# A change to a kernel

A Trainium2 kernel in raw Bass. Each change is traced through the code before it is run; then its result is given, and at the end why.

## The inputs

The reference program's inputs, by name, type and shape:

~~~text
L0_attn_hidden_states: float32 [8, 256, 512]
L0_attn_qkv_w: float32 [12288, 512]
L0_attn_out_w: float32 [512, 4096]
L0_attn_gate_w: float32 [4096, 512]
L0_attn_norm_w: float32 [4096]
L0_ffn_router_w: float32 [512, 16]
L0_ffn_router_b: float32 [16]
L0_ffn_router_bias: float32 [16]
L0_ffn_ew1: float32 [16, 512, 128]
L0_ffn_eb1: float32 [16, 128]
L0_ffn_ew2: float32 [16, 512, 128]
L0_ffn_eb2: float32 [16, 128]
L0_ffn_ew3: float32 [16, 128, 512]
L0_ffn_eb3: float32 [16, 512]
L0_ffn_sw1: float32 [512, 256]
L0_ffn_sb1: float32 [256]
L0_ffn_sw2: float32 [512, 256]
L0_ffn_sb2: float32 [256]
L0_ffn_sw3: float32 [256, 512]
L0_ffn_sb3: float32 [512]
L1_attn_Wqkv: float32 [512, 384]
L1_attn_bqkv: float32 [384]
L1_attn_Wo: float32 [128, 512]
L1_attn_bo: float32 [512]
L1_ffn_A: float32 [64, 16, 512]
L1_ffn_B: float32 [64, 512, 16]
L1_ffn_Wr: float32 [64, 512]
~~~

## The kernel

This version passes the check below. Parts that the changes do not touch are left out, as marked.

~~~python
from contextlib import ExitStack
import numpy as np
import concourse.bass as bass
from concourse import mybir
F32 = mybir.dt.float32
F32R = mybir.dt.float32r
I32 = mybir.dt.int32
ALU = mybir.AluOpType
ACT = mybir.ActivationFunctionType
AX_X = mybir.AxisListType.X
P = 128
B, S, D = 8, 256, 512
T = B * S
NT = T // P
KC = D // P
GT = 512
NG = T // GT
TPG = GT // P
EPS = 1e-5
H, DH, BLOCK = 32, 128, 32
NP_ = H // 2
SEC = KC * P
NSEC = 6
WCOLS = NSEC * SEC + 2 * SEC
OCOLS = 2 * D
FILLS = 8
MC = S + P
E, INTER, GROUPS = 16, 128, 4
NE = E + 2
XCOLS = 3 * SEC + 2
# ... lines 31 to 39 stand in the diff
C_TRI, C_ONES, C_EARLY, C_THR, C_TILE = 0, P, 2 * P, 2 * P + E * E, 2 * P + E * E + NTHR
C_ALL = C_TILE + NTILES
class Chain:
    def __init__(self, eng, sem):
        self.eng, self.sem, self.n = eng, sem, 0
    def link(self, ins):
        self.n += 1
        ins.then_inc(self.sem, 1)
        self.eng.wait_ge(self.sem, self.n)
# ... lines 49 to 55 left out
def normalise_and_route(nc, acc, x_ready, xh, xl, ident, loads, xn_dram, dma_xn, split, rwh, rwl, r_lo, logits):
    name = "ln0"
    with ExitStack() as ctx:
        def sem(n):
            return ctx.enter_context(nc.semaphore(f"{name}_{n}"))
# ... lines 61 to 66 left out
        v_chain, v_var, a_root, v_xn, pe_xt, a_hi, v_lo, pe_route, v_route = (
            sem(n) for n in ("v_chain", "v_var", "a_root", "v_xn", "pe_xt", "a_hi", "v_lo", "pe_route", "v_route"))
        block = ctx.enter_context(nc.Block())
        @block.sync
        def _(sp):
            loads(sp)
            for g in range(NG):
                sp.wait_ge(v_xn, g + 1)
                for t in range(g * TPG, (g + 1) * TPG):
                    sp.dma_start(xn_dram[t * P:(t + 1) * P, :], acc[:, t, :]).then_inc(dma_xn, 16)
        block.gpsimd(split)
        @block.vector
        def _(v):
            c = Chain(v, v_chain)
            def normalise(g):
# ... lines 82 to 88 left out
                v.tensor_scalar(var[:, g, :], mv[:, g, :, 1], EPS, None, ALU.add).then_inc(v_var, 1)
# ... lines 90 to 93 left out
                ins.then_inc(v_xn, 1)
            def low(g):
                for k in range(KC):
                    n = g * KC + k
                    v.wait_ge(a_hi, n + 1)
                    v.tensor_tensor(xl[:, k, g * GT:(g + 1) * GT], ps[n % 8][:],
                                    xh[:, k, g * GT:(g + 1) * GT].bitcast(F32), ALU.subtract).then_inc(v_lo, 1)
# ... lines 101 to 108 left out
        def _(a):
            def roots(g):
                a.wait_ge(v_var, g + 1)
                a.activation(root[:, g, :], var[:, g, :], ACT.Sqrt).then_inc(a_root, 1)
            roots(0)
            for g in range(NG):
                if g + 1 < NG:
                    roots(g + 1)
                for k in range(KC):
                    a.wait_ge(pe_xt, g * KC + k + 1)
                    a.copy(xh[:, k, g * GT:(g + 1) * GT], ps[(g * KC + k) % 8][:]).then_inc(a_hi, 1)
        @block.tensor
        def _(pe):
            for g in range(NG):
                pe.wait_ge(v_xn, g + 1)
# ... lines 124 to 133 left out
            for t in range(NT):
                m = slice(t * P, (t + 1) * P)
                parts = [(xh[:, k, m], xl[:, k, m], rwh[:, k, :], rwl[:, k, :]) for k in range(KC)]
                ins = three_passes(pe, ps[0][:, t * E:(t + 1) * E], parts, True, True)
            ins.then_inc(pe_route, 1)
def three_passes(pe, out, parts, start, stop):
    n = len(parts)
    for i, (wh, wl, mh, ml) in enumerate(parts):
        pe.matmul(out, wh, mh, start=start and i == 0, stop=False)
        pe.matmul(out, wh, ml, start=False, stop=False)
# ... lines 144 to 150 stand in the diff
    token_slots = [nc.dram_tensor(f"token_slots{i}", (SLOTS, 1), I32, kind="Internal").ap() for i in range(TABLES)]
    y_slots = nc.dram_tensor("y_slots", (SLOTS, D), F32, kind="Internal").ap()
    with ExitStack() as top:
        ident = top.enter_context(nc.sbuf_tensor("ident", [P, P], F32))
        acc = top.enter_context(nc.sbuf_tensor("acc", [P, NT, D], F32))
        slot_of = top.enter_context(nc.sbuf_tensor("slot_of", [P, CHOSEN, NT], I32))
        gate_of = top.enter_context(nc.sbuf_tensor("gate_of", [P, CHOSEN, NT], F32))
        expert_of = top.enter_context(nc.sbuf_tensor("expert_of", [P, NTILES], I32))
        token_at = top.enter_context(nc.sbuf_tensor("token_at", [P, SLOTS // P], I32))
        table_in = top.enter_context(nc.semaphore("token_table_in"))
        with ExitStack() as ctx:
            attention_and_shared(nc, ctx, x_tiles, xn_dram, token_slots, w_pairs, o_pairs, decay, norm_w, router_w,
# ... lines 163 to 172 stand in the diff
    def sb(name, shape, dt=F32):
        return ctx.enter_context(nc.sbuf_tensor(name, shape, dt))
    def sem(name):
        return ctx.enter_context(nc.semaphore(name))
    xh = sb("xh", [P, KC, T], F32R)
    xl = sb("xl", [P, KC, T], F32R)
    sqacc = sb("sqacc", [P, T])
    logits = sb("logits", [P, NT * E])
    wh = sb("wh", [P, WCOLS], F32R)
    wl = sb("wl", [P, WCOLS], F32R)
    oh = sb("oh", [P, OCOLS], F32R)
    ol = sb("ol", [P, OCOLS], F32R)
# ... lines 185 to 194 left out
    vt = sb("vt", [P, TPG, 2 * DH])
# ... lines 196 to 200 left out
    s_x = [sem(f"dma_x{g}") for g in range(NG)]
    s_c = sem("dma_consts")
    dma_w, dma_o, dma_d = sem("dma_w"), sem("dma_o"), sem("dma_d")
    w_hi, w_lo, o_hi, o_lo = sem("w_hi"), sem("w_lo"), sem("o_hi"), sem("o_lo")
    nw_ready, dma_rw, r_hi, r_lo, dma_xn = (sem(n) for n in ("nw_ready", "dma_rw", "r_hi", "r_lo", "dma_xn"))
    rwh = yh[0][:, 0:KC * E].rearrange("p (k e) -> p k e", k=KC)
    rwl = yl[0][:, 0:KC * E].rearrange("p (k e) -> p k e", k=KC)
    dma_z, dma_side, dma_sh, v_side, v_shift, a_exp = (
        sem(n) for n in ("dma_z", "dma_side", "dma_sh", "v_side", "v_shift", "a_exp"))
# ... lines 210 to 219 left out
    def load_first(sp):
        sp.dma_start(ident[:], ident_in).then_inc(s_c, 16)
        sp.dma_start(nw[:], norm_w).then_inc(s_c, 16)
        for g in range(NG):
            for t in range(TPG):
                sp.dma_start(acc[:, g * TPG + t, :], x_tiles[g * TPG + t]).then_inc(s_x[g], 16)
        sp.dma_start(yf[0][:, 0:KC * E], router_w).then_inc(dma_rw, 16)
        load_pair(sp, 0)
    def split_first(pool):
# ... lines 229 to 233 left out
        pool.tensor_tensor(yl[0][:, 0:KC * E], yf[0][:, 0:KC * E], yh[0][:, 0:KC * E].bitcast(F32),
                           ALU.subtract).then_inc(r_lo, 1)
        pool.wait_ge(dma_w, 16)
        for j in range(FILLS):
# ... lines 238 to 240 left out
            pool.tensor_tensor(wl[:, c], wraw[:, c], wh[:, c].bitcast(F32), ALU.subtract).then_inc(w_lo, 1)
        pool.wait_ge(dma_o, 16)
        for j in range(2):
            c = slice(j * D, (j + 1) * D)
            pool.tensor_copy(oh[:, c], oraw[:, c]).then_inc(o_hi, 1)
            pool.wait_ge(o_hi, j + 1)
            pool.tensor_tensor(ol[:, c], oraw[:, c], oh[:, c].bitcast(F32), ALU.subtract).then_inc(o_lo, 1)
# ... lines 248 to 253 left out
    with ExitStack() as inner:
        def ps(name):
            return inner.enter_context(nc.psum_tensor(name, [P, GT], F32))
# ... lines 257 to 260 left out
        pe_proj, pe_s, pe_av, pe_out = sem("pe_proj"), sem("pe_s"), sem("pe_av"), sem("pe_out")
        a_ev, a_sq, a_yh = sem("a_ev"), sem("a_sq"), sem("a_yh")
        v_dec, v_mask, v_y, v_yl, v_acc, p_zero, p_sq = (
            sem(n) for n in ("v_dec", "v_mask", "v_y", "v_yl", "v_acc", "p_zero", "p_sq"))
# ... lines 265 to 274 left out
        def _(sp):
            sp.dma_start(tok_ids[:], token_ids).then_inc(dma_z, 16)
            for table in token_slots:
                cells = table.rearrange("(c n) o -> c (n o)", c=P // 8)
                sp.dma_start(cells, zeros.rearrange("(c n) -> c n", c=P // 8)).then_inc(dma_z, 16)
# ... lines 280 to 289 left out
            sp.dma_start(sbias[:], shared_b).then_inc(dma_side, 16)
            sp.wait_ge(w_lo, NP_ * FILLS)
            sp.dma_start(wraw[:, WCOLS - 4 * SEC:], shared_w).then_inc(dma_sh, 16)
            sp.wait_ge(o_lo, NP_ * 2)
            sp.dma_start(oraw[:], shared_o).then_inc(dma_sh, 16)
        @block.tensor
        def _(pe):
            def project_head(pn, gn, fill, j):
# ... lines 298 to 306 left out
                three_passes(pe, pj[j % 2][:], parts, True, True).then_inc(pe_proj, 1)
# ... lines 308 to 333 left out
            def project_out(p, g, u):
# ... lines 335 to 337 left out
                for t in range(TPG):
# ... lines 339 to 343 left out
                    three_passes(pe, op[t % 2][:], parts, True, True).then_inc(pe_out, 1)
# ... lines 345 to 361 left out
        def _(a):
            dst = [qT[:, 0, :], kT[:, 0, :], gT[:, 0, :], qT[:, 1, :], kT[:, 1, :], gT[:, 1, :],
# ... lines 364 to 378 left out
            def split_high(pn, j):
                a.wait_ge(dma_w, pn * 16 + 16)
                a.copy(wh[:, section(j)], wraw[:, section(j)]).then_inc(w_hi, 1)
            def run(p, g, attend, project, more):
                u = p * NG + g
                split = more and g == 2
# ... lines 385 to 398 left out
                if more and g == NG - 1:
                    a.wait_ge(dma_o, p * 16 + 32)
                    a.wait_ge(pe_out, u * TPG + TPG)
                    for h in range(2):
                        a.copy(oh[:, h * D:(h + 1) * D], oraw[:, h * D:(h + 1) * D]).then_inc(o_hi, 1)
            all_steps(a, run)
        @block.vector
        def _(v):
            def decays(p):
                v.wait_ge(dma_d, p * 16 + 16)
                v.tensor_copy(dcur[:], draw[:])
                v.tensor_copy(nwcur[:], nw[:, bass.ds(p * 2, 2)]).then_inc(v_dec, 1)
# ... lines 411 to 418 left out
            def y_low(u, h):
                v.wait_ge(a_yh, u * 2 + h + 1)
                v.scalar_tensor_tensor(yl[h][:], yf[h][:], nwcur[:, h:h + 1], yh[h][:].bitcast(F32),
                                       ALU.mult, ALU.subtract).then_inc(v_yl, 1)
# ... lines 423 to 445 left out
        def _(pool):
            pool.wait_ge(dma_xn, 16 * NT)
            pool.memset(acc[:], 0.0).then_inc(p_zero, 1)
# ... lines 449 to 456 left out
            def split_low(pn, j):
                pool.wait_ge(w_hi, pn * FILLS + j + 1)
                c = section(j)
                pool.tensor_tensor(wl[:, c], wraw[:, c], wh[:, c].bitcast(F32), ALU.subtract).then_inc(w_lo, 1)
            def run(p, g, attend, project, more):
# ... lines 462 to 469 left out
                if more and g == NG - 1:
                    for h in range(2):
                        pool.wait_ge(o_hi, p * 2 + 3 + h)
                        c = slice(h * D, (h + 1) * D)
                        pool.tensor_tensor(ol[:, c], oraw[:, c], oh[:, c].bitcast(F32),
                                           ALU.subtract).then_inc(o_lo, 1)
# ... lines 476 to 480 left out
class Routing:
# ... lines 482 to 508 left out
    def choose(self, v, g):
        over_e = [P, NT, E]
        if g == 0:
# ... lines 512 to 516 left out
            v.tensor_tensor(self.lg, self.lg, self.red.unsqueeze(2).to_broadcast(over_e),
                            ALU.subtract).then_inc(self.v_shift, 1)
# ... lines 519 to 538 left out
    def place_slots(self, v, prefix, totals, slot_of, ready):
# ... lines 540 to 565 left out
        for i, m in enumerate((self.m0, self.m1)):
# ... lines 567 to 572 left out
            v.tensor_copy(slot_of[:, i, :], s).then_inc(ready, 1)
# ... lines 574 to 590 left out
def shared_expert(nc, outer, x_tiles, token_slots, b3, router, wraw, oraw, sbias, consts, wh, wl, oh, ol, xh, xl, dcur,
                  qT, kT, gT, yf, yh, yl, sq, acc, sqacc, ident, tok_ids, dma_sh, dma_z, slot_of, gate_of, expert_of,
                  token_at, table_in):
    def sem(name):
        return outer.enter_context(nc.semaphore(name))
# ... lines 596 to 599 left out
    q = {n: sem(n) for n in names}
    ids_out = [sem(f"ids_out{k}") for k in range(TABLES)]
    parts = [dcur[:, k // 2, (k % 2) * P:(k % 2) * P + SLOTS // P].bitcast(I32) for k in range(TABLES)]
    XB = 4
    x_in = [sem(f"x_in{i}") for i in range(XB)]
# ... lines 605 to 614 left out
    def _(sp):
        sp.dma_start(b3s, b3).then_inc(q["dma_b3"], 16)
# ... lines 617 to 621 left out
    def _(pool):
# ... lines 623 to 630 left out
        for k in range(TABLES):
            pool.wait_ge(ids_out[k], 16 * NT * CHOSEN // TABLES)
# ... lines 633 to 637 left out
        pool.tensor_tensor(token_at[:], parts[0], parts[2], ALU.add).then_inc(table_in, 1)
    @block.tensor
    def _(pe):
        def inner_fill(g, j):
# ... lines 642 to 650 left out
            three_passes(pe, fills[j][:], terms, True, True).then_inc(q["pe_fill"], 1)
# ... lines 652 to 671 left out
        for g in range(NG):
# ... lines 673 to 679 left out
            for t in range(TPG):
# ... lines 681 to 687 left out
                three_passes(pe, op[n % 2][:], parts, False, True).then_inc(q["pe_out2"], 1)
    @block.scalar
    def _(a):
        a.wait_ge(dma_sh, 32)
        for j in range(4):
            c = slice(j * SEC, (j + 1) * SEC)
            a.copy(wh[:, c], sraw[:, c]).then_inc(q["sh_hi"], 1)
        for h in range(2):
            c = slice(h * D, (h + 1) * D)
            a.copy(oh[:, c], oraw[:, c]).then_inc(q["so_hi"], 1)
# ... lines 698 to 702 left out
        def high(g, h):
# ... lines 704 to 706 left out
            a.copy(yh[h][:], yf[h][:]).then_inc(q["a_yh2"], 1)
        a.wait_ge(q["v_var2"], 1)
        a.activation(root, mean, ACT.Sqrt).then_inc(q["a_root2"], 1)
        for g in range(NG):
            for h in range(2):
                half(g, h)
            if g == 1:
                a.wait_ge(q["pe_sums"], 1)
                for i in range(NG):
                    a.wait_ge(q["pe_gt"], i + 1)
                    a.copy(gate_t[:, i * GT:(i + 1) * GT], misc[i % 2][0:E + 1, :]).then_inc(q["a_gt"], 1)
# ... lines 718 to 720 left out
    def _(v):
        for j in range(4):
            v.wait_ge(q["sh_hi"], j + 1)
            c = slice(j * SEC, (j + 1) * SEC)
            v.tensor_tensor(wl[:, c], sraw[:, c], wh[:, c].bitcast(F32), ALU.subtract).then_inc(q["sh_lo"], 1)
# ... lines 726 to 736 left out
        def low(g, h):
            v.wait_ge(q["a_yh2"], 2 * g + h + 1)
            v.tensor_tensor(yl[h][:], yf[h][:], yh[h][:].bitcast(F32), ALU.subtract).then_inc(q["v_yl2"], 1)
        for g in range(NG):
            for h in range(2):
                product(g, h)
            if g == 0:
                router.gates_and_experts(v, gate_of, expert_of, gates, q["v_gates"])
                for h in range(2):
                    v.wait_ge(q["so_hi"], h + 1)
                    cc = slice(h * D, (h + 1) * D)
                    v.tensor_tensor(ol[:, cc], oraw[:, cc], oh[:, cc].bitcast(F32), ALU.subtract).then_inc(q["so_lo"], 1)
                rsqrt(v, q["a_root2"], 1, router.chain, mean, root, rs)
            for h in range(2):
                low(g, h)
            tiles = range(g * TPG, (g + 1) * TPG)
            for t in tiles:
                v.wait_ge(x_in[t % XB], 16 * (t // XB + 1))
                v.scalar_tensor_tensor(acc[:, t, :], acc[:, t, :], rs[:, t:t + 1], xbuf[t % XB], ALU.mult,
                                       ALU.add).then_inc(q["v_res"], 1)
            for t in tiles:
# ... lines 758 to 764 stand in the diff
        return [sb(f"{name}{i}", shape, dt) for i in range(2)]
    def sem(name):
        return ctx.enter_context(nc.semaphore("e_" + name))
    W12 = 2 * SEC + 2
    raw12, raw3 = pair("eraw12", [P, W12]), pair("eraw3", [P, SEC])
    xin, cur = pair("exin", [P, 2, D]), pair("ecur", [P, 2], I32)
    eh, el, bias = pair("eh", [P, 3 * SEC], F32R), pair("el", [P, 3 * SEC], F32R), pair("ebias", [P, 2])
    xth, xtl = pair("exth", [P, KC, SLOT_T], F32R), pair("extl", [P, KC, SLOT_T], F32R)
# ... lines 773 to 782 stand in the diff
    y_tiles = y_slots.rearrange("(p i s) d -> i p s d", p=P, s=2)
    block = ctx.enter_context(nc.Block())
    def w(j):
        return slice(j * SEC, (j + 1) * SEC)
    def all_steps(eng, run):
        for r in (-1, 0):
            for b in range(2):
                run(r, b)
# ... lines 791 to 803 stand in the diff
    @block.sync
    def _(sp):
        def expert(i):
            return sp.value_load(expert_of[0:1, bass.ds(i, 1)], min_val=0, max_val=E - 1)
        def load12(i, b):
            e = expert(i)
            wait(sp, v_lo, i * 2 - 2)
            sp.dma_start(raw12[b][:], ex[e, :, 0:W12]).then_inc(dma_w[b], 16)
        def load3(i, b):
# ... lines 813 to 821 stand in the diff
                load12(i, n)
# ... lines 823 to 828 stand in the diff
                sp.wait_ge(v_y, i + 1)
# ... lines 830 to 836 stand in the diff
            is_tile, i, half, n = tile(r, b, 2)
            if not is_tile:
                return
            pe.wait_ge(dma_x[n], half * 32 + 32)
            for h in range(2):
                wait(pe, v_xl, i * 2 - 3 + h)
                for k in range(2):
# ... lines 844 to 847 left out
        def inner(r, b):
            is_tile, i, _, n = tile(r, b, 1)
            if not is_tile:
                return
            pe.wait_ge(v_xl, i * 2 + 2)
            wait(pe, v_hf, i - 1)
# ... lines 854 to 861 left out
        def outputs(r, b):
            is_tile, i, _, n = tile(r, b, 0)
# ... lines 864 to 867 left out
            for s in range(2):
                wait(pe, (a_y, v_y)[s], i)
# ... lines 870 to 878 left out
    def _(a):
        def run(r, b):
            is_tile, i, half, n = tile(r, b, 2)
            if is_tile:
                wait(a, pe_h, i - 1)
                for h in range(2):
                    a.wait_ge(pe_xt, i * 2 + h + 1)
                    a.copy(xth[n][:, 2 * h:2 * h + 2, :], xt[n][h][:]).then_inc(a_xh, 1)
            is_3, i3, half3, n3 = tile(r, b, 1)
            if is_3:
                wait(a, pe_o, i3 * 2 - 2)
                a.wait_ge(dma_w3[n3], half3 * 16 + 16)
                a.copy(eh[n3][:, w(2)], raw3[n3][:]).then_inc(a_hi3, 1)
            if is_tile:
# ... lines 893 to 898 stand in the diff
                a.activation(s1[n3][:], hp[n3][:, 0, :], ACT.Silu, bias=bias[n3][:, 0:1]).then_inc(a_s, 1)
                a.wait_ge(v_hf, i3 + 1)
                a.copy(hh[n3][:], hf[n3][:]).then_inc(a_hh, 1)
            is_tile, i, half, n = tile(r, b, 0)
            if is_tile:
                a.wait_ge(pe_o, i * 2 + 1)
                wait(a, dma_y[n], half * 16)
                a.copy(yb[n][:, 0, :], op[0][:]).then_inc(a_y, 1)
        all_steps(a, run)
    @block.vector
    def _(v):
        def run(r, b):
            is_tile, i, half, n = tile(r, b, 2)
            if is_tile:
                for h in range(2):
                    v.wait_ge(a_xh, i * 2 + h + 1)
                    v.tensor_tensor(xtl[n][:, 2 * h:2 * h + 2, :], xt[n][h][:], xth[n][:, 2 * h:2 * h + 2, :].bitcast(F32),
                                    ALU.subtract).then_inc(v_xl, 1)
                for j in range(2):
                    v.wait_ge(a_hi, i * 2 + j + 1)
                    if j == 0:
                        wait(v, v_hf, i - 1)
                        v.tensor_copy(bias[n][:], raw12[n][:, 2 * SEC:W12])
                    v.tensor_tensor(el[n][:, w(j)], raw12[n][:, w(j)], eh[n][:, w(j)].bitcast(F32),
                                    ALU.subtract).then_inc(v_lo, 1)
            is_tile, i, half, n = tile(r, b, 1)
            if is_tile:
                v.wait_ge(a_s, i + 1)
                wait(v, v_hl, i - 1)
# ... lines 928 to 930 left out
                v.tensor_tensor(hl[n][:], hf[n][:], hh[n][:].bitcast(F32), ALU.subtract).then_inc(v_hl, 1)
            is_tile, i, half, n = tile(r, b, 0)
            if is_tile:
                v.wait_ge(pe_o, i * 2 + 2)
                wait(v, dma_y[n], half * 16)
# ... lines 936 to 938 left out
    def _(pool):
        def indices(i, n):
            pool.wait_ge(table_in, 1)
            pool.tensor_copy(cur[n][:], token_at[:, bass.ds(i * 2, 2)]).then_inc(p_cur, 1)
            pool.wait_ge(p_cur, i + 1)
        def gather(n):
            for s in range(2):
                pool.indirect_dma_start(xin[n][:, s, :], None, xn_dram,
                                        bass.IndirectOffsetOnAxis(ap=cur[n][:, s:s + 1], axis=0)).then_inc(dma_x[n], 16)
# ... lines 948 to 950 left out
        def run(r, b):
            is_tile, i, half, n = tile(r, b, 4)
            if is_tile:
                wait(pool, dma_x[n], half * 32)
                indices(i, n)
                pool.wait_ge(pe_xt, i * 2 - 2)
            is_3, i3, _, n3 = tile(r, b, 1)
            if is_3:
                pool.wait_ge(a_hi3, i3 + 1)
                pool.tensor_tensor(el[n3][:, w(2)], raw3[n3][:], eh[n3][:, w(2)].bitcast(F32),
# ... lines 961 to 996 stand in the diff
        var = isb("l1_var", [P, TPG])
        root = isb("l1_root", [P, TPG])
        rstd = isb("l1_rstd", [P, TPG])
        qkv = isb("l1_qkv", [P, 3, GT])
        vt = isb("l1_v", [P, TPG, DH])
        pr = isb("l1_p", [P, TPG, S])
        pt = [isb(f"l1_pt{i}", [P, 2 * S]) for i in range(2)]
        mx = isb("l1_mx", [P, TPG])
        sm = isb("l1_sum", [P, TPG])
        oh = isb("l1_oh", [P, GT], F32R)
        ol = isb("l1_ol", [P, GT], F32R)
# ... lines 1008 to 1015 left out
        gs = isb("l1_gs", [P, GT])
        hf = isb("l1_hf", [P, GT])
        hh = [isb(f"l1_hh{i}", [P, GT], F32R) for i in range(2)]
        hl = [isb(f"l1_hl{i}", [P, GT], F32R) for i in range(2)]
        ob = [inner.enter_context(nc.psum_tensor(f"l1_ob{i}", [P, D], F32)) for i in range(TPG)]
        hb = [inner.enter_context(nc.psum_tensor(f"l1_hb{i}", [P, GT], F32)) for i in range(2)]
        mb = [inner.enter_context(nc.psum_tensor(f"l1_mb{i}", [P, GT], F32)) for i in range(2)]
# ... lines 1023 to 1044 stand in the diff
            if g < NG:
                events += [("gates", g, 0), ("attend", g, 0)]
        h_fill, h_taken, m_fill, m_taken = {}, [], {}, []
        for what, g, i in events:
# ... lines 1049 to 1055 stand in the diff
                                "probs": (q["a_pt"], 2 * g + i + 1), "attend": (q["v_ol"], g + 1),
                                "mix": (q["a_ge"], NR * g + i + 1), "xt": (q["v_xl"], KC * g + i + 1)}[what])
        @block.tensor
        def _(pe):
            def fill(banks, fills, taken, key):
                n = fills[key]
                if n >= 2:
                    pe.wait_ge(*taken[n - 2])
                return banks[n % 2]
            def outputs(g, i):
                pe.wait_ge(q["v_hl"], NR * g + i + 1)
                c = slice(i * D, (i + 1) * D)
                for t in range(TPG):
                    m = slice(t * P, (t + 1) * P)
                    ins = three_passes(pe, ob[t][:], [(hh[i % 2][:, m], hl[i % 2][:, m], wb[0][:, c], wb[1][:, c])],
                                       False, i == NR - 1)
# ... lines 1072 to 1084 stand in the diff
                        c = slice(i * SEC + k * P, i * SEC + (k + 1) * P)
                        parts.append((wq[0][:, c], wq[1][:, c], xh[g % 2][:, k, :], xl[g % 2][:, k, :]))
                    three_passes(pe, bank[:], parts, True, True).then_inc(q["pe_h"], 1)
                    continue
# ... lines 1089 to 1096 stand in the diff
                                  wr[1][:, k * K1:(k + 1) * K1]) for k in range(KC)]
                        ins = three_passes(pe, bank[:, t * K1:(t + 1) * K1], parts, True, True)
                elif what == "xt":
                    if i == 0:
                        pe.wait_ge(q["v_xn"], g + 1)
                    for t in range(TPG):
                        ins = pe.transpose(bank[:, t * P:(t + 1) * P], stage[:, t, i * P:(i + 1) * P], ident[:])
                elif what == "vt":
# ... lines 1105 to 1115 left out
                elif what == "probs":
                    pe.wait_ge(q["v_prob"], 2 * g + i + 1)
                    for kt in range(2):
                        for t in range(2):
                            ins = pe.transpose(bank[:, kt * S + t * P:kt * S + (t + 1) * P],
                                               pr[:, 2 * i + t, kt * P:(kt + 1) * P], ident[:])
                elif what == "attend":
                    pe.wait_ge(q["a_pt"], 2 * g + 2)
                    for b in range(2):
                        for kt in range(2):
                            ins = pe.matmul(bank[:, b * S:(b + 1) * S], vt[:, 2 * b + kt, :],
                                            pt[b][:, kt * S:(kt + 1) * S], start=kt == 0, stop=kt == 1)
# ... lines 1128 to 1143 stand in the diff
                        parts.append((wa[0][:, c], wa[1][:, c], xh[g % 2][:, k, :], xl[g % 2][:, k, :]))
                    three_passes(pe, bank[:], parts, True, True).then_inc(q["pe_h"], 1)
# ... lines 1146 to 1151 stand in the diff
                ins.then_inc(q["pe_m"], 1)
                if what == "mix" and i:
                    outputs(g, i - 1)
                if what == "mix" and i == NR - 1:
                    outputs(g, i)
# ... lines 1157 to 1163 stand in the diff
                    a.activation(root[:], var[:], ACT.Sqrt).then_inc(q["a_root"], 1)
                    continue
                if what == "qkv":
                    n = h_fill[what, g, i]
                    if g == i == 0:
                        a.wait_ge(dma_c, 32)
                    a.wait_ge(q["pe_h"], n + 1)
                    if g:
                        a.wait_ge(q["pe_m"], m_fill["attend", g - 1, 0] + 1)
                    a.activation(qkv[:, i, :], hb[n % 2][:], ACT.Identity, bias=bq[:, i:i + 1]).then_inc(q["a_qkv"], 1)
# ... lines 1174 to 1191 left out
                if what == "xt":
                    a.copy(xh[g % 2][:, i, :], bank[:]).then_inc(q["a_xh"], 1)
                elif what == "vt":
                    a.copy(vt[:].rearrange("p t d -> p (t d)"), bank[:]).then_inc(q["a_vt"], 1)
                elif what == "gates":
                    a.copy(gh[:], bank[0:K1, :]).then_inc(q["a_gh"], 1)
                elif what == "probs":
                    a.copy(pt[i][:], bank[:]).then_inc(q["a_pt"], 1)
                elif what == "attend":
                    a.copy(oh[:], bank[:]).then_inc(q["a_oh"], 1)
                elif what == "mix":
                    a.copy(gs[:], bank[:]).then_inc(q["a_ge"], 1)
                    a.wait_ge(q["v_hf"], NR * g + i + 1)
                    a.copy(hh[i % 2][:], hf[:]).then_inc(q["a_hh"], 1)
        @block.vector
# ... lines 1207 to 1221 stand in the diff
                    tiles = range(g * TPG, (g + 1) * TPG)
                    v.wait_ge(q["v_comb"], 2 * TPG * (g + 1))
                    for t in tiles:
                        ins = v.bn_stats(stat[:, t % TPG, :], acc[:, t, :])
                    c.link(ins)
                    for t in range(TPG):
                        ins = v.bn_aggr(mv[:, t, :], stat[:, t, :])
                    c.link(ins)
                    v.tensor_scalar(var[:], mv[:, :, 1], EPS, None, ALU.add).then_inc(q["v_var"], 1)
                    v.wait_ge(q["v_var"], g + 1)
# ... lines 1232 to 1235 left out
                    ins.then_inc(q["v_xn"], 1)
# ... lines 1237 to 1239 left out
                if what == "route":
                    v.wait_ge(q["pe_m"], n + 1)
                    v.tensor_copy(sr[:].rearrange("p t k -> p (t k)"), bank[:, 0:TPG * K1]).then_inc(q["v_r"], 1)
# ... lines 1243 to 1275 left out
                elif what == "xt":
                    v.wait_ge(q["a_xh"], KC * g + i + 1)
                    v.tensor_tensor(xl[g % 2][:, i, :], bank[:], xh[g % 2][:, i, :].bitcast(F32),
                                    ALU.subtract).then_inc(q["v_xl"], 1)
                elif what == "gates":
                    v.wait_ge(q["a_gh"], g + 1)
                    v.tensor_tensor(gl[:], bank[0:K1, :], gh[:].bitcast(F32),
                                    ALU.subtract).then_inc(q["v_gl"], 1)
                elif what == "attend":
                    v.wait_ge(q["a_oh"], g + 1)
                    v.tensor_tensor(ol[:], bank[:], oh[:].bitcast(F32), ALU.subtract).then_inc(q["v_ol"], 1)
                elif what == "mix":
                    h = h_fill[what, g, i]
                    v.wait_ge(q["pe_h"], h + 1)
                    v.wait_ge(q["a_ge"], NR * g + i + 1)
                    if NR * g + i:
                        v.wait_ge(q["v_hl"], NR * g + i)
                    v.tensor_tensor(hf[:], hb[h % 2][:], gs[:], ALU.mult).then_inc(q["v_hf"], 1)
                    v.wait_ge(q["a_hh"], NR * g + i + 1)
                    v.tensor_tensor(hl[i % 2][:], hf[:], hh[i % 2][:].bitcast(F32),
                                    ALU.subtract).then_inc(q["v_hl"], 1)
                    if i == NR - 1:
                        for t in range(TPG):
                            tile = acc[:, g * TPG + t, :]
                            v.wait_ge(q["pe_out"], g * TPG + t + 1)
                            v.wait_ge(q["p_bo"], g * TPG + t + 1)
# ... lines 1302 to 1333 stand in the diff
                    if t % TPG == 0:
                        pool.wait_ge(q["v_xn"], g + 1)
                    pool.tensor_tensor(acc[:, t, :], acc[:, t, :], bo[:], ALU.add).then_inc(q["p_bo"], 1)
                if g + 1 < NG:
                    gather(g + 1, 0)
                    gather(g + 1, 1)
        @block.sync
# ... lines 1341 to 1351 stand in the diff
            sp.wait_ge(q["dma_out"], 16 * NT)
def decay_tables():
    slope = (1.0 / 2.0 ** (8.0 / H)) ** (np.arange(H) + 1.0) * (1.0 - 1.0 / (31 + 1e-5) + 1e-5)
    n_m = np.arange(S)[None, :] - np.arange(P)[:, None]
    d = np.where(n_m >= 0, np.exp(-slope[:, None, None] * np.maximum(n_m, 0)), 0.0).astype(np.float32)
    d = np.concatenate([d, d[:, :, :P]], 2)
    return np.ascontiguousarray(d.reshape(NP_, 2, P, MC).transpose(0, 2, 1, 3))
def route_consts():
    def rows(x):
# ... lines 1361 to 1365 left out
def chunks(w):
    return w.reshape(KC, P, -1).transpose(1, 0, 2)
def layouts(a):
    qkv = a["L0_attn_qkv_w"].reshape(H, 3, DH, KC, P).transpose(0, 1, 4, 3, 2)
# ... lines 1370 to 1375 left out
    ex = np.concatenate([first(a["L0_ffn_ew1"]), first(a["L0_ffn_ew2"])] + biases + [a["L0_ffn_ew3"]], 2)
    halves = [a[n].reshape(KC, P, 2, INTER).transpose(2, 1, 0, 3).reshape(2, P, SEC) for n in ("L0_ffn_sw1", "L0_ffn_sw2")]
    wqkv = a["L1_attn_Wqkv"].reshape(KC, P, 3, DH).transpose(1, 2, 0, 3).reshape(P, 3 * SEC)
    wa = a["L1_ffn_A"].reshape(NR, P, KC, P).transpose(3, 0, 2, 1).reshape(P, NR * SEC)
    wb = a["L1_ffn_B"].transpose(0, 2, 1).reshape(NR, P, D).transpose(1, 0, 2).reshape(P, NR * D)
    return {
# ... lines 1382 to 1386 left out
        "router_w": chunks(a["L0_ffn_router_w"]).reshape(P, KC * E),
        "router_rows": np.concatenate([a["L0_ffn_router_b"], a["L0_ffn_router_bias"]]),
        "route_consts": route_consts(),
        "zeros": np.zeros(SLOTS, np.int32),
        "token_ids": np.arange(T, dtype=np.int32).reshape(NT, P).T,
        "shared_w": np.concatenate([halves[0][0], halves[1][0], halves[0][1], halves[1][1]], 1),
        "shared_o": a["L0_ffn_sw3"].reshape(2, INTER, D).transpose(1, 0, 2).reshape(P, OCOLS),
# ... lines 1394 to 1406 stand in the diff
def kernel(**inputs):
    import concourse.bacc as bacc
    from concourse.bass_utils import run_bass_kernel_spmd
    nc = bacc.Bacc("TRN2", target_bir_lowering=False, num_devices=1)
    arrays, aps = {}, {}
    for name, a in layouts({k: np.asarray(v) for k, v in inputs.items()}).items():
        a = np.ascontiguousarray(a)
# ... lines 1414 to 1418 left out
~~~

## The check

Each version is built for the chip and then run in the instruction-level simulator with its race detector on. The run must end, and the outputs must be finite and agree with the reference within bounds. A version can fail by a data race, a semaphore race, a deadlock, NaN or inf, wrong values, a read of memory that it has not written, or a refusal by the build. The simulator fills memory that was never written with NaN and refuses most reads of bytes that still belong to an earlier tile.

## Change 1, to the kernel above

~~~diff
--- before.py
+++ after.py
@@ -31,9 +31,17 @@
 K1, RANK, TOPK = 64, 16, 16
 NR = K1 * RANK // P
 NEG = -3.0e38
+L_R = 3 * SEC
+L_O = L_R + KC * K1
+L_A = L_O + D
+L_B = L_A + NR * SEC
+L_USED = L_B + NR * D
+PIECE = 384
+PIECES = -(-L_USED // PIECE)
+L_ALL = PIECES * PIECE
 SLOT_T = 256
 CHOSEN = 2
-NTILES = -(-(CHOSEN * T + E * (SLOT_T - 1)) // SLOT_T)
+NTILES = E + (CHOSEN * T - E) // SLOT_T
 SLOTS = NTILES * SLOT_T
 TABLES = 4
 NTHR = T // SLOT_T
@@ -144,7 +152,7 @@
         ins = pe.matmul(out, wl, mh, start=False, stop=stop and i == n - 1)
     return ins
 def two_layers(nc, x, w_pairs, o_pairs, decay, norm_w, router_w, router_rows, route_consts, token_ids, zeros, shared_w,
-               shared_o, shared_b, ex, b3, w_qkv, b_qkv, w_o, b_o, w_r, w_a, w_b, sel, ident_in, out):
+               shared_o, shared_b, ex, b3, l1_w, b_qkv, b_o, sel, ident_in, out):
     x_tiles = x.rearrange("b (s p) d -> (b s) p d", p=P)
     out_tiles = out.rearrange("b (s p) d -> (b s) p d", p=P)
     xn_dram = nc.dram_tensor("xn_rows", (T, D), F32, kind="Internal").ap()
@@ -163,10 +171,11 @@
                                  router_rows, route_consts, token_ids, zeros, shared_w, shared_o, shared_b, b3, ident_in,
                                  ident, acc, slot_of, gate_of, expert_of, token_at, table_in)
         with ExitStack() as ctx:
-            routed_experts(nc, ctx, ex, xn_dram, y_slots, ident, expert_of, token_at, table_in)
-        with ExitStack() as ctx:
-            layer_one(nc, ctx, w_qkv, b_qkv, w_o, b_o, w_r, w_a, w_b, sel, ident, acc, slot_of, gate_of, y_slots,
-                      out_tiles)
+            w1h = ctx.enter_context(nc.sbuf_tensor("l1_wh", [P, L_ALL], F32R))
+            w1l = ctx.enter_context(nc.sbuf_tensor("l1_wl", [P, L_ALL], F32R))
+            with ExitStack() as inner:
+                routed_experts(nc, inner, ex, l1_w, xn_dram, y_slots, ident, expert_of, token_at, table_in, w1h, w1l)
+            layer_one(nc, ctx, w1h, w1l, b_qkv, b_o, sel, ident, acc, slot_of, gate_of, y_slots, out_tiles)
 def attention_and_shared(nc, ctx, x_tiles, xn_dram, token_slots, w_pairs, o_pairs, decay, norm_w, router_w,
                          router_rows, route_consts, token_ids, zeros, shared_w, shared_o, shared_b, b3, ident_in,
                          ident, acc, slot_of, gate_of, expert_of, token_at, table_in):
@@ -758,7 +767,7 @@
                 v.wait_ge(q["v_res"], t + 1)
                 v.wait_ge(q["pe_out2"], t + 1)
                 v.tensor_tensor(acc[:, t, :], op[t % 2][:], acc[:, t, :], ALU.add).then_inc(q["v_acc2"], 1)
-def routed_experts(nc, ctx, ex, xn_dram, y_slots, ident, expert_of, token_at, table_in):
+def routed_experts(nc, ctx, ex, l1_w, xn_dram, y_slots, ident, expert_of, token_at, table_in, w1h, w1l):
     def sb(name, shape, dt=F32):
         return ctx.enter_context(nc.sbuf_tensor(name, shape, dt))
     def pair(name, shape, dt=F32):
@@ -773,10 +782,13 @@
     s1, hf = pair("es", [P, SLOT_T]), pair("ehf", [P, SLOT_T])
     hh, hl = pair("ehh", [P, SLOT_T], F32R), pair("ehl", [P, SLOT_T], F32R)
     yb = pair("ey", [P, 2, D])
+    l1raw = pair("l1_raw", [P, PIECE])
     xt = [[ctx.enter_context(nc.psum_tensor(f"ext{i}{j}", [P, 2, SLOT_T], F32)) for j in range(2)] for i in range(2)]
     hp = [ctx.enter_context(nc.psum_tensor(f"ehp{i}", [P, 2, SLOT_T], F32)) for i in range(2)]
     op = [ctx.enter_context(nc.psum_tensor(f"eop{i}", [P, D], F32)) for i in range(2)]
-    dma_w, dma_w3, dma_x, dma_y = ([sem(f"{n}{i}") for i in range(2)] for n in ("dma_w", "dma_w3", "dma_x", "dma_y"))
+    dma_w, dma_w3, dma_x, dma_y, dma_l1 = ([sem(f"{n}{i}") for i in range(2)]
+                                           for n in ("dma_w", "dma_w3", "dma_x", "dma_y", "dma_l1"))
+    a_l1, p_l1 = sem("a_l1"), sem("p_l1")
     pe_xt, pe_h, pe_o, a_hi, a_hi3, a_xh, a_s, a_hh, a_y, v_lo, v_xl, v_hf, v_hl, v_y, p_lo3, p_cur = (
         sem(n) for n in ("pe_xt", "pe_h", "pe_o", "a_hi", "a_hi3", "a_xh", "a_s", "a_hh", "a_y", "v_lo", "v_xl",
                          "v_hf", "v_hl", "v_y", "p_lo3", "p_cur"))
@@ -791,13 +803,13 @@
         with eng.Fori(1, NTILES // 2 - 2) as r:
             for b in range(2):
                 run(r, b)
-        for r in (NTILES // 2 - 2, NTILES // 2 - 1):
+        for r in range(NTILES // 2 - 2, (NTILES + 1) // 2):
             for b in range(2):
                 run(r, b)
-    def tile(r, b, ahead):
+    def tile(r, b, ahead, n=NTILES):
         r, b = r + (b + ahead) // 2, (b + ahead) % 2
         i = r * 2 + b
-        return not isinstance(i, int) or 0 <= i < NTILES, i, r, b
+        return not isinstance(i, int) or 0 <= i < n, i, r, b
     def wait(eng, sem_, n):
         if not isinstance(n, int) or n > 0:
             eng.wait_ge(sem_, n)
@@ -813,9 +825,12 @@
             e = expert(i)
             wait(sp, p_lo3, i - 1)
             sp.dma_start(raw3[b][:], ex[e, :, W12:W12 + SEC]).then_inc(dma_w3[b], 16)
+        def load_piece(i, b):
+            wait(sp, p_l1, i - 1)
+            sp.dma_start(l1raw[b][:], l1_w[:, bass.ds(i * PIECE, PIECE)]).then_inc(dma_l1[b], 16)
         load12(0, 0)
+        load3(0, 0)
         load12(1, 1)
-        load3(0, 0)
         def run(r, b):
             is_tile, i, _, n = tile(r, b, 4)
             if is_tile:
@@ -823,6 +838,9 @@
             is_tile, i, _, n = tile(r, b, 3)
             if is_tile:
                 load3(i, n)
+            is_piece, i, _, n = tile(r, b, 2, PIECES)
+            if is_piece:
+                load_piece(i, n)
             is_tile, i, _, n = tile(r, b, 0)
             if is_tile:
                 sp.wait_ge(a_y, i + 1)
@@ -830,7 +848,7 @@
                 sp.dma_start(y_tiles[i], yb[n][:]).then_inc(dma_y[n], 16)
         all_steps(sp, run)
         for b in range(2):
-            sp.wait_ge(dma_y[b], 16 * NTILES // 2)
+            sp.wait_ge(dma_y[b], 16 * ((NTILES + 1 - b) // 2))
     @block.tensor
     def _(pe):
         def rows_transposed(r, b):
@@ -893,6 +911,10 @@
                 a.wait_ge(dma_w[n], half * 16 + 16)
                 for j in range(2):
                     a.copy(eh[n][:, w(j)], raw12[n][:, w(j)]).then_inc(a_hi, 1)
+            is_piece, k, half_k, nk = tile(r, b, 0, PIECES)
+            if is_piece:
+                a.wait_ge(dma_l1[nk], half_k * 16 + 16)
+                a.copy(w1h[:, bass.ds(k * PIECE, PIECE)], l1raw[nk][:]).then_inc(a_l1, 1)
             if is_3:
                 a.wait_ge(pe_h, i3 + 1)
                 wait(a, v_hf, i3 - 1)
@@ -961,36 +983,29 @@
                                    ALU.subtract).then_inc(p_lo3, 1)
             if is_tile:
                 gather(n)
+            is_piece, k, _, nk = tile(r, b, 0, PIECES)
+            if is_piece:
+                c = bass.ds(k * PIECE, PIECE)
+                pool.wait_ge(a_l1, k + 1)
+                pool.tensor_tensor(w1l[:, c], l1raw[nk][:], w1h[:, c].bitcast(F32), ALU.subtract).then_inc(p_l1, 1)
         all_steps(pool, run)
-def layer_one(nc, ctx, w_qkv, b_qkv, w_o, b_o, w_r, w_a, w_b, sel_in, ident, acc, slot_of, gate_of, y_slots, out_tiles):
+def layer_one(nc, ctx, w1h, w1l, b_qkv, b_o, sel_in, ident, acc, slot_of, gate_of, y_slots, out_tiles):
     def sb(name, shape, dt=F32):
         return ctx.enter_context(nc.sbuf_tensor(name, shape, dt))
     def sem(name):
         return ctx.enter_context(nc.semaphore(name))
-    QK = 3 * SEC
-    RAWS = 3
-    wq = [sb("l1_wqh", [P, QK], F32R), sb("l1_wql", [P, QK], F32R)]
-    wo = [sb("l1_woh", [P, D], F32R), sb("l1_wol", [P, D], F32R)]
-    wr = [sb("l1_wrh", [P, KC * K1], F32R), sb("l1_wrl", [P, KC * K1], F32R)]
-    wa = [sb("l1_wah", [P, NR * KC * P], F32R), sb("l1_wal", [P, NR * KC * P], F32R)]
-    wb = [sb("l1_wbh", [P, NR * D], F32R), sb("l1_wbl", [P, NR * D], F32R)]
+    wq, wr, wo, wa, wb = ((w1h[:, a:b], w1l[:, a:b])
+                          for a, b in ((0, L_R), (L_R, L_O), (L_O, L_A), (L_A, L_B), (L_B, L_USED)))
     sel = sb("l1_sel", [K1, NR * P], F32R)
     bq = sb("l1_bq", [P, 3])
     bo = sb("l1_bo", [P, D])
     xh = [sb(f"x1h{i}", [P, KC, GT], F32R) for i in range(2)]
     xl = [sb(f"x1l{i}", [P, KC, GT], F32R) for i in range(2)]
     dma_c = sem("l1_dma_c")
-    dma_s = [sem(f"l1_dma_s{i}") for i in range(RAWS)]
-    s_hi, s_lo, s_bo = sem("l1_hi"), sem("l1_lo"), sem("l1_bo_added")
-    pieces = [(w_qkv, wq, j * SEC, SEC) for j in range(3)] + [(w_r, wr, 0, KC * K1), (w_o, wo, 0, D)]
-    n_sel = NR * P // D
-    pieces += [(sel_in, None, j * D, D) for j in range(n_sel)]
-    for j in range(NR):
-        pieces += [(w_a, wa, j * SEC, SEC), (w_b, wb, j * D, D)]
+    s_sel = sem("l1_sel_ready")
     with ExitStack() as inner:
         def isb(name, shape, dt=F32):
             return inner.enter_context(nc.sbuf_tensor(name, shape, dt))
-        raw = [isb(f"l1_raw{i}", [P, D]) for i in range(RAWS)]
         stage = isb("l1_stage", [P, TPG, D])
         stat = isb("l1_stat", [P, TPG, 6])
         mv = isb("l1_mv", [P, TPG, 2])
@@ -1023,22 +1038,28 @@
         SCALE = float(np.float32(1.0) / np.sqrt(np.float32(DH)))
         names = ("pe_h", "pe_m", "pe_out", "a_qkv", "a_vt", "a_exp", "a_rexp", "a_gh", "a_pt", "a_oh", "a_ge", "a_hh",
                  "v_chain", "v_r", "v_nm", "v_max", "v_prob", "v_g", "v_gl", "v_ol", "v_hf", "v_hl", "v_fin",
-                 "v_var", "a_root", "v_xn", "a_xh", "v_xl", "p_bo", "dma_y", "v_comb", "dma_out")
+                 "v_var", "a_root", "v_xn", "a_xh", "v_xl", "p_bo", "v_comb", "dma_out")
         q = {n: sem(f"l1_{n}") for n in names}
+        dma_y, dma_sel = [sem(f"l1_dma_y{t}") for t in range(TPG)], sem("l1_dma_sel")
+        sel_raw = [gs[0:K1, :], hf[0:K1, :]]
+        def rows_of(g, i, t):
+            if g == 0 and i:
+                return pt[t - 2][:] if t >= 2 else pr[:, 2 * t:2 * t + 2, :].rearrange("p a s -> p (a s)")
+            return stage[:, t, :]
         block = inner.enter_context(nc.Block())
-        def combine(g):
-            return [("gather", g, 0), ("combine", g, 0), ("gather", g, 1), ("combine", g, 1), ("norm", g, 0)]
-        events = combine(0) + [("xt", 0, k) for k in range(KC)]
+        events = [("combine", 0, 0), ("combine", 0, 1), ("norm", 0, 0)] + [("xt", 0, k) for k in range(KC)]
         for g in range(NG + 1):
             mix = [("mix", g - 1, j) for j in range(NR)] if g else []
             if g < NG:
                 events += [("qkv", g, 0), ("qkv", g, 1), ("qkv", g, 2), ("route", g, 0), ("vt", g, 0),
                            ("score", g, 0), ("score", g, 1)]
+            if g + 1 < NG:
+                events += [("combine", g + 1, 0)]
             events += mix[:NR // 2]
             if g < NG:
                 events += [("probs", g, 0), ("probs", g, 1)]
             if g + 1 < NG:
-                events += combine(g + 1)
+                events += [("combine", g + 1, 1), ("norm", g + 1, 0)]
             events += mix[NR // 2:]
             if g + 1 < NG:
                 events += [("xt", g + 1, k) for k in range(KC)]
@@ -1049,7 +1070,7 @@
             if what in ("qkv", "mix"):
                 h_fill[what, g, i] = len(h_taken)
                 h_taken.append((q["a_qkv"], 3 * g + i + 1) if what == "qkv" else (q["v_hf"], NR * g + i + 1))
-            if what not in ("qkv", "norm", "gather", "combine"):
+            if what not in ("qkv", "norm", "combine"):
                 m_fill[what, g, i] = len(m_taken)
                 m_taken.append({"route": (q["v_r"], g + 1), "vt": (q["a_vt"], g + 1),
                                 "score": (q["a_exp"], 2 * g + i + 1), "gates": (q["v_gl"], g + 1),
@@ -1072,13 +1093,11 @@
                     if i == NR - 1:
                         ins.then_inc(q["pe_out"], 1)
             for what, g, i in events:
-                if what in ("gather", "combine", "norm"):
+                if what in ("combine", "norm"):
                     continue
                 if what == "qkv":
                     if i == 0:
                         pe.wait_ge(q["v_xl"], KC * (g + 1))
-                    if g == 0:
-                        pe.wait_ge(s_lo, i + 1)
                     bank = fill(hb, h_fill, h_taken, (what, g, i))
                     parts = []
                     for k in range(KC):
@@ -1089,8 +1108,6 @@
                 if what != "mix":
                     bank = fill(mb, m_fill, m_taken, (what, g, i))
                 if what == "route":
-                    if g == 0:
-                        pe.wait_ge(s_lo, 4)
                     for t in range(TPG):
                         tok = slice(t * P, (t + 1) * P)
                         parts = [(xh[g % 2][:, k, tok], xl[g % 2][:, k, tok], wr[0][:, k * K1:(k + 1) * K1],
@@ -1128,16 +1145,12 @@
                 elif what == "mix":
                     if i == 0:
                         pe.wait_ge(q["v_ol"], g + 1)
-                        if g == 0:
-                            pe.wait_ge(s_lo, 5)
                         for t in range(TPG):
                             if g:
                                 pe.wait_ge(q["v_fin"], TPG * (g - 1) + t + 1)
                             tt = slice(t * P, (t + 1) * P)
-                            three_passes(pe, ob[t][:], [(oh[:, tt], ol[:, tt], wo[0][:], wo[1][:])], True, False)
+                            three_passes(pe, ob[t][:], [(oh[:, tt], ol[:, tt], wo[0], wo[1])], True, False)
                     bank = fill(hb, h_fill, h_taken, (what, g, i))
-                    if g == 0:
-                        pe.wait_ge(s_lo, 5 + n_sel + 2 * i + 2)
                     parts = []
                     for k in range(KC):
                         c = slice(i * SEC + k * P, i * SEC + (k + 1) * P)
@@ -1146,6 +1159,7 @@
                     bank = fill(mb, m_fill, m_taken, (what, g, i))
                     if i == 0:
                         pe.wait_ge(q["v_gl"], g + 1)
+                        pe.wait_ge(s_sel, 2)
                     s = sel[:, i * P:(i + 1) * P]
                     pe.matmul(bank[:], s, gh[:], start=True, stop=False)
                     ins = pe.matmul(bank[:], s, gl[:], start=False, stop=True)
@@ -1157,7 +1171,7 @@
         @block.scalar
         def _(a):
             for what, g, i in events:
-                if what in ("gather", "combine"):
+                if what == "combine":
                     continue
                 if what == "norm":
                     a.wait_ge(q["v_var"], g + 1)
@@ -1207,15 +1221,15 @@
         def _(v):
             c = Chain(v, q["v_chain"])
             for what, g, i in events:
-                if what in ("vt", "qkv", "probs", "gather"):
+                if what in ("vt", "qkv", "probs"):
                     continue
                 if what == "combine":
-                    v.wait_ge(q["dma_y"], 16 * TPG * (2 * g + i + 1))
                     if i:
                         v.wait_ge(q["v_comb"], TPG * (2 * g + 1))
                     for t in range(TPG):
                         tt = g * TPG + t
-                        v.scalar_tensor_tensor(acc[:, tt, :], stage[:, t, :], gate_of[:, i, tt:tt + 1], acc[:, tt, :],
+                        v.wait_ge(dma_y[t], 16 * (2 * g + i + 1))
+                        v.scalar_tensor_tensor(acc[:, tt, :], rows_of(g, i, t), gate_of[:, i, tt:tt + 1], acc[:, tt, :],
                                                ALU.mult, ALU.add).then_inc(q["v_comb"], 1)
                     continue
                 if what == "norm":
@@ -1302,32 +1316,21 @@
                             v.tensor_tensor(tile, ob[t][:], tile, ALU.add).then_inc(q["v_fin"], 1)
         @block.gpsimd
         def _(pool):
-            def split(n):
-                _, dst, c0, w = pieces[n]
-                c, r = slice(c0, c0 + w), raw[n % RAWS]
-                pool.wait_ge(dma_s[n % RAWS], 16 * (n // RAWS + 1))
-                if dst is None:
-                    pool.tensor_copy(sel[:, c], r[0:K1, :]).then_inc(s_lo, 1)
-                    return
-                pool.tensor_copy(dst[0][:, c], r[:, 0:w]).then_inc(s_hi, 1)
-                pool.wait_ge(s_hi, n + 1 - (n_sel if n > 5 else 0))
-                pool.tensor_tensor(dst[1][:, c], r[:, 0:w], dst[0][:, c].bitcast(F32), ALU.subtract).then_inc(s_lo, 1)
             def gather(g, i):
-                if i:
+                if g and i:
                     pool.wait_ge(q["v_comb"], TPG * (2 * g + 1))
                 elif g:
                     pool.wait_ge(q["pe_m"], m_fill["xt", g - 1, KC - 1] + 1)
                 for t in range(TPG):
                     tt = g * TPG + t
                     pool.indirect_dma_start(
-                        stage[:, t, :], None, y_slots,
-                        bass.IndirectOffsetOnAxis(ap=slot_of[:, i, tt:tt + 1], axis=0)).then_inc(q["dma_y"], 16)
+                        rows_of(g, i, t), None, y_slots,
+                        bass.IndirectOffsetOnAxis(ap=slot_of[:, i, tt:tt + 1], axis=0)).then_inc(dma_y[t], 16)
             gather(0, 0)
-            for n in range(2):
-                split(n)
             gather(0, 1)
-            for n in range(2, len(pieces)):
-                split(n)
+            pool.wait_ge(dma_sel, 32)
+            for j in range(2):
+                pool.tensor_copy(sel[:, j * D:(j + 1) * D], sel_raw[j]).then_inc(s_sel, 1)
             pool.wait_ge(dma_c, 32)
             for g in range(NG):
                 for t in range(g * TPG, (g + 1) * TPG):
@@ -1341,11 +1344,8 @@
         def _(sp):
             sp.dma_start(bq[:], b_qkv).then_inc(dma_c, 16)
             sp.dma_start(bo[:], b_o.partition_broadcast(P)).then_inc(dma_c, 16)
-            for n, (src, dst, c0, w) in enumerate(pieces):
-                if n >= RAWS:
-                    sp.wait_ge(s_lo, n - RAWS + 1)
-                rows = P if dst else K1
-                sp.dma_start(raw[n % RAWS][0:rows, 0:w], src[:, c0:c0 + w]).then_inc(dma_s[n % RAWS], 16)
+            for j in range(2):
+                sp.dma_start(sel_raw[j], sel_in[:, j * D:(j + 1) * D]).then_inc(dma_sel, 16)
             for t in range(NT):
                 sp.wait_ge(q["v_fin"], t + 1)
                 sp.dma_start(out_tiles[t], acc[:, t, :]).then_inc(q["dma_out"], 16)
@@ -1394,13 +1394,10 @@
         "shared_b": np.concatenate([a["L0_ffn_sb1"].reshape(2, INTER), a["L0_ffn_sb2"].reshape(2, INTER)]).T,
         "ex": ex,
         "b3": np.concatenate([a["L0_ffn_eb3"], a["L0_ffn_sb3"][None]], 0),
-        "w_qkv": wqkv,
+        "l1_w": np.concatenate([wqkv, chunks(a["L1_ffn_Wr"].T).reshape(P, KC * K1), a["L1_attn_Wo"], wa, wb,
+                                np.zeros((P, L_ALL - L_USED), np.float32)], 1),
         "b_qkv": a["L1_attn_bqkv"].reshape(3, DH).T,
-        "w_o": a["L1_attn_Wo"],
         "b_o": a["L1_attn_bo"],
-        "w_r": chunks(a["L1_ffn_Wr"].T).reshape(P, KC * K1),
-        "w_a": wa,
-        "w_b": wb,
         "sel": np.repeat(np.eye(K1, dtype=np.float32), RANK, axis=1),
         "ident_in": np.eye(P, dtype=np.float32),
     }
~~~

### Trace

1. The diff, hunk by hunk.
 - Constants: L_R to L_ALL, PIECE, PIECES; NTILES gets a new formula, so SLOTS changes.
 - `two_layers`: five weight inputs become `l1_w`; `l1_wh`, `l1_wl` are allocated around both phases.
 - `routed_experts`: `l1raw` pair, `dma_l1` pair, `a_l1`, `p_l1`; `all_steps` tail, `tile(..., n)`, `load_piece` on SP, `load3(0, 0)` moved, last `dma_y` waits; ACT copy into `w1h`, Pool subtract into `w1l`.
 - `layer_one`: weight views, `raw`, `dma_s`, `s_hi`, `s_lo` removed; `dma_y` becomes four semaphores; `dma_sel`, `s_sel`, `sel_raw`, `rows_of`; events regrouped; PE waits on `s_lo` removed, `s_sel` added; V waits per tile; Pool gathers and SP loads changed.
 - `layouts`: weights concatenated and zero-padded.

2. Constants. NTILES = 16 + (4096 - 16) // 256 = 31, where it was 32. Sixteen experts with remainder 1 each need at most 31 tiles, so the bound holds. SLOTS = 7936, which divides by 16 (496) and by 256 (31), so both visible rearranges work. `token_at` is [128, 62], matching the `SLOTS // P` slices. How `place_slots` maps positions to slots is left out. L_USED = 1536 + 256 + 512 + 4096 + 4096 = 10496, PIECES = 28, L_ALL = 10752.

3. Does a loop trip index past 31 tiles or 28 pieces? Inside the Fori, `tile` always returns true. The trips are r = 1..12. With ahead 4, r = 12, b = 1 gives i = 29. Pieces with ahead 2 give i = 27, the last one. The static trips are r = 13, 14, 15: ahead 4 gives 30 then refuses 31; ahead 0 gives k = 26, 27 at r = 13, and 28 is refused. At r = 15 only tile 30 is stored. Final waits are 16 * 16 for b = 0 and 16 * 15 for b = 1, matching the 16 even and 15 odd tiles.

4. Is `l1raw` safe? Piece 2 reuses slot 0 after `wait(sp, p_l1, i - 1)`, that is p_l1 >= 1. That increment is on Pool's subtract of piece 0, which itself followed `pool.wait_ge(a_l1, k + 1)`, so both readers are finished. A middle piece 14 waits for p_l1 >= 13. Piece 27 waits for 26. One DMA is in flight per `dma_l1` semaphore, and ACT waits `half_k * 16 + 16`, for example 16 for piece 0 and 224 for piece 27. The slot reuse is closed.

5. Could SP and the compute engines block each other? At step s = 0 SP runs `load12(4)`, `load3(3)`, `load_piece(2)`, needing v_lo >= 6, p_lo3 >= 2, p_l1 >= 1, all made at compute step 0. That step needs tile 2's load12, tile 1's load3 and piece 0, all issued in SP's step -2. The same two-step lead holds later, and `load3(0, 0)` merely precedes `load12(1, 1)`. No cycle shows.

6. Space. The two weight buffers take 86016 bytes per partition. Routed buffers total about 80.9 KB including 3072 for `l1raw`; `acc` is 32768, `ident` 512, and small tables follow. The sum is about 200.8 KB against about 212,800 bytes usable, more than 5 KiB spare. In `layer_one` the old weights and `raw` were 83968 + 6144 = 90112, so that phase shrinks by 4096. Operands are SBUF on ACT and Pool, legal for both.

7. Removed waits on `s_lo`: who writes the weights first? `w1h` and `w1l` are filled by pieces 0..27, all inside the routed block, which precedes the layer-one block, and the views cover columns 0 to 10496. `sel` is written by Pool after `dma_sel` >= 32, the total of two loads, and PE waits `s_sel` >= 2 before the first mix matmul. `gs` is then written only after that PE work, and `hf` after `a_ge`, so the staged halves of `sel` are not overwritten by the printed lines early.

8. `rows_of(0, 1, t)` puts second-choice rows in `pr` (t = 0, 1) and `pt` (t = 2, 3), [P, 512] fp32 each. Is a later writer ordered? Softmax and the ACT copy into `pt` depend on qkv, which depends on `v_xl`, `v_xn`, then the norm that waits `v_comb` >= 8. Those bytes are covered.

9. The gather semaphores. Pool runs `gather(0, 0)` then `gather(0, 1)`. The guard is now `if g and i:`, so for g = 0 no wait lies between them; formerly `if i:` held the second until v_comb >= 4. For t = 0 the first gather writes `stage[:, 0, :]` and the second writes `pr`, and both do `.then_inc(dma_y[t], 16)` on dma_y[0]. V's first combine waits `v.wait_ge(dma_y[t], 16 * (2 * g + i + 1))`, that is 16, then reads `stage`. Can 16 arrive without the first gather finished?

10. Both are in flight at once, and the semaphore runs to 32. The Trainium skill, DMA page, states that participating engines finish independently, each adding its own part, and that with two DMAs in flight on one semaphore a wait for the first's count can pass through the second's early completions; sharing a queue does not order completion. So 16 can consist of, say, 12 increments from the first and 4 from the second. Splitting by t separates neighbouring tiles but not the two choices of one tile. All four of dma_y[0..3] have this shape.

11. Does some other line order the pair? Between the two calls Pool executes only the loop of `indirect_dma_start`; `pool.wait_ge(dma_sel, 32)` comes after both. V's wait is the only consumer. The second wait, 32, is a full total and sound. For g >= 1, `gather(g, 1)` waits `v_comb` >= 4 * (2g + 1) and `gather(g, 0)` waits for PE's last `xt` transpose of g - 1, so just one gather per semaphore is outstanding there. The hazard is confined to the first group, but lies on every run's path.

12. Remaining order: V's `combine(g + 1, 0)` now comes before the mix; its gather needs `pe_m` of xt g, an earlier PE event, and Pool's `v_xn` g + 1, also earlier. No deadlock.

13. Weighing: the routed additions, the loop bounds and the weight views close on printed lines. The wait for 16 on dma_y[t], which two unordered gathers can meet, does not. It exists whatever the timing, since nothing in program order separates the gathers. The read of `stage` behind it is a data race by consequence, but the ambiguous wait comes first. The forecast is a semaphore race; a checker treating gathers of one queue as finishing in order would be the main way to a pass.

Verdict before the run: it fails with a semaphore race (chance of passing: 14 in 100).

### Result

The version failed with a semaphore race.

~~~text
SemaphoreRace: DVE (I-7478) waits for semaphore $239 l1_dma_y0 >= 16, which can be met by Pool (I-8168) (incremented it to 16) and also by Pool (I-8180) (incremented it to 32): on hardware the wait may pass after either.
~~~

## Trying a fix

Steps 9 to 11 found it. The vector wait I-7478 for 16 on `l1_dma_y0` belongs to `combine(0, 0)` at t = 0; I-8168 is `gather(0, 0)` and I-8180, reaching 32, is `gather(0, 1)`. Each choice of each tile needs its own count.

~~~diff
--- before.py
+++ after.py
@@ -1041,5 +1041,6 @@
                  "v_var", "a_root", "v_xn", "a_xh", "v_xl", "p_bo", "v_comb", "dma_out")
         q = {n: sem(f"l1_{n}") for n in names}
-        dma_y, dma_sel = [sem(f"l1_dma_y{t}") for t in range(TPG)], sem("l1_dma_sel")
+        dma_y = [[sem(f"l1_dma_y{i}{t}") for t in range(TPG)] for i in range(2)]
+        dma_sel = sem("l1_dma_sel")
         sel_raw = [gs[0:K1, :], hf[0:K1, :]]
         def rows_of(g, i, t):
@@ -1229,5 +1230,5 @@
                     for t in range(TPG):
                         tt = g * TPG + t
-                        v.wait_ge(dma_y[t], 16 * (2 * g + i + 1))
+                        v.wait_ge(dma_y[i][t], 16 * (g + 1))
                         v.scalar_tensor_tensor(acc[:, tt, :], rows_of(g, i, t), gate_of[:, i, tt:tt + 1], acc[:, tt, :],
                                                ALU.mult, ALU.add).then_inc(q["v_comb"], 1)
@@ -1326,5 +1327,5 @@
                     pool.indirect_dma_start(
                         rows_of(g, i, t), None, y_slots,
-                        bass.IndirectOffsetOnAxis(ap=slot_of[:, i, tt:tt + 1], axis=0)).then_inc(dma_y[t], 16)
+                        bass.IndirectOffsetOnAxis(ap=slot_of[:, i, tt:tt + 1], axis=0)).then_inc(dma_y[i][t], 16)
             gather(0, 0)
             gather(0, 1)
~~~

Each semaphore now has one gather per group, so 16 * (g + 1) counts only that gather and its predecessors. A next group's gather follows the earlier wait through `pe_m` or `v_comb`. Both first-group gathers stay in flight together, into separate bytes. Four more semaphores are live, eight instead of four; the message's $239 leaves some doubt about the 256. A fault hidden behind the first, perhaps in left-out lines, is the larger risk. Chance of passing: 80 in 100.

The patched version passed the check.

The run confirms that separate semaphores for the two choices remove the semaphore race and that no second fault shows in the check; the patched version was not run on a chip. The patch cures the fault: both first-group gathers stay in flight together and the per-tile waits remain. It costs four more semaphores, which the build accepted. The try's sentence "Each choice of each tile needs its own count" holds only while both first-group gathers stay in flight together and each choice of each tile is waited for on its own. One semaphore per choice, awaited at the full 64 * (g + 1), would also be sound, without the per-tile waits (not run).

## Why change 1 failed

By the Trainium skill, DMA page, a count short of the total of two DMAs in flight on one semaphore does not say which has landed. Here the second gather's increments were ordered neither after the wait for 16 nor after the first gather's increments. Before the change, `if i:` held the second gather until `v_comb` reached 4, after the vector engine had passed its one wait for the first, 64 on the single `dma_y`.

A chip could be harmed too: the same page reports stale reads on trn2 in a test program whose DMAs in flight shared one semaphore. Here `scalar_tensor_tensor` could add stale `stage` bytes into `acc` (not run).

The trace in hindsight. Steps 9 to 11 decided it: the guard `if g and i:`, the shared `dma_y[t]` and the wait for 16, with later groups correctly cleared.

Step 7 is false in "PE waits `s_sel` >= 2 before the first mix matmul": `pe.wait_ge(s_sel, 2)` stands after the `wo` and `wa` passes of that event, ahead of the first matmul that reads `sel`. Nothing is harmed by it. Steps 7 and 8 also lean on left-out lines for the waits before `gs`, `pr` and `pt` are overwritten; the patched version's pass raises no objection there.

The first result settles the doubt in step 13: for this wait for 16 on their shared semaphore, the checker does not take the two gathers of one queue as finishing in order.

To carry over. When a change removes a wait between two DMAs so that they overlap, check whether they still increment one semaphore. If they do, a wait for the first one's count is sound only if the second's increments are ordered after that wait or after the first's increments. Otherwise give the second its own semaphore, or wait for the total of both.
